# A change to a kernel

A Trainium2 kernel in Tile for eight cores. Each change is traced through the code before it is run; then its result is given, and at the end why.

## The inputs

From the reference program:

~~~python
kernel_name = 'mk_macaron_d1_jaxref_r4_0c7779'
~~~

The reference program's inputs, by name, type and shape, before any split over the cores:

~~~text
L0_attn_x: bfloat16 [4, 1024, 256]
L0_attn_W_dq: bfloat16 [256, 64]
L0_attn_W_uq: bfloat16 [64, 256]
L0_attn_W_dkv: bfloat16 [256, 64]
L0_attn_W_uk: bfloat16 [64, 256]
L0_attn_W_uv: bfloat16 [64, 256]
L0_attn_W_o: bfloat16 [256, 256]
L0_ffn_gate_weight: bfloat16 [8, 256]
L0_ffn_gate_up_proj: bfloat16 [8, 512, 256]
L0_ffn_down_proj: bfloat16 [8, 256, 256]
L0_ffn_similarity_matrix: bfloat16 [8, 8]
~~~

## The kernel

This version passes the check below.

~~~python
from collections import deque
import numpy as np
import concourse.bass as bass
from concourse import mybir
F16 = mybir.dt.float16
BF = mybir.dt.bfloat16
F32 = mybir.dt.float32
U32 = mybir.dt.uint32
ALU = mybir.AluOpType
ACT = mybir.ActivationFunctionType
AX = mybir.AxisListType
GROUPS = [list(range(8))]
BIG = 60000.0
def input_shard_spec():
    every = ("core_a", "core_b", "hbm")
    return {
        "L0_attn_x": (("core_a", "core_b"), None, None),
        "L0_ffn_gate_up_proj": (every, None, None),
        "L0_ffn_down_proj": (every, None, None),
    }
class K:
    pass
def load_consts(k):
    nc, cp = k.nc, k.cp
    g, d = k.ins["L0_ffn_gate_up_proj"], k.ins["L0_ffn_down_proj"]
    k.wg = k.wp.tile([128, 4, 256], BF, tag="wng", name="wg", bufs=4)
    nc.sync.dma_start(out=k.wg[:], in_=g[0].rearrange("(t p) h -> p t h", p=128))
    cst = np.zeros((128, 521), np.float16)
    cst[:, 0:128] = np.eye(128)
    cst[:, 256:264] = np.arange(8)
    cst[16::32, 264] = 1.0
    for q in range(64):
        cst[q, 265 + q : 521 : 64] = 1.0
    cc = cp.tile([128, 521], F16, name="cst")
    nc.scalar.dma_start(out=cc[:], in_=nc.inline_tensor(cst, name="c_cst")[:, :])
    pid = nc.partition_id()
    k.par = pid % 2
    k.bat = pid // 2
    x = k.ins["L0_attn_x"]
    k.x = cp.tile([128, 4, 256], BF, name="x")
    xv = x[0].rearrange("(t i p) d -> p i t d", t=4, i=128, p=2)
    nc.sync.dma_start(out=k.x[:, 0:2], in_=xv[bass.ds(k.par, 1), :, 0:2].squeeze(0))
    nc.scalar.dma_start(out=k.x[:, 2:4], in_=xv[bass.ds(k.par, 1), :, 2:4].squeeze(0))
    k.wd = k.wp.tile([128, 2, 256], BF, tag="wng", name="wd", bufs=4)
    k.mine = k.wp.tile([128, 3, 512], BF, tag="wng", name="mine", bufs=4)
    nc.sync.dma_start(out=k.wd[:], in_=d[0].rearrange("(t p) f -> p t f", p=128))
    k.id16 = cc[:, 0:128]
    k.sel = cc[:, 265:521]
    k.idb = cp.tile([128, 128], BF, name="idb")
    nc.vector.tensor_copy(k.idb[:], k.id16)
    k.mhalf = cp.tile([128, 4], F32, name="mhalf")
    nc.vector.memset(k.mhalf[:], -0.5)
    warm = cp.tile([128, 4], F32, name="warm")
    nc.scalar.activation(warm[:], k.mhalf[:], ACT.Silu)
    k.Vaug = cp.tile([128, 8, 16, 17], F16, name="Vaug")
    nc.vector.memset(k.Vaug[:, :, :, 16:17], 1.0)
    k.P = []
    for T in range(4):
        p = cp.tile([128, 8, 4, 128], F16, name=f"P{T}")
        nc.vector.memset(p[:, 0, :, 0:64], 0.0)
        k.P.append(p)
    k.KT = cp.tile([128, 4, 4, 1024], F16, name="KT")
    k.L = []
    for T in range(4):
        q = cp.tile([128, 128], F16, name=f"L{T}")
        nc.vector.memset(q[:], 0.0)
        k.L.append(q)
    k.Wuk = cp.tile([64, 16, 32], BF, name="Wukp")
    k.Wuq = cp.tile([128, 16, 32], BF, name="Wuqp")
    nc.vector.memset(k.Wuk[:], 0.0)
    nc.vector.memset(k.Wuq[:], 0.0)
    k.zero = cp.tile([128, 512], F16, name="zero")
    nc.vector.memset(k.zero[:], 0.0)
    gw = cp.tile([8, 256], BF, name="gw")
    nc.scalar.dma_start(out=gw[:], in_=k.ins["L0_ffn_gate_weight"][:, :])
    k.sim = cp.tile([8, 8], BF, name="sim")
    nc.sync.dma_start(out=k.sim[:], in_=k.ins["L0_ffn_similarity_matrix"][:, :])
    k.gw = gw
    k.wgT = [cp.tile([128, 8, 512], BF, name=f"wgT{i}") for i in range(2)]
    k.wdT = cp.tile([128, 8, 512], BF, name="wdT")
    k.cc = cc
    k.id32 = cp.tile([8, 8], F32, name="id32")
    nc.vector.tensor_copy(k.id32[:], k.id16[0:8, 0:8])
    k.iota8 = cp.tile([128, 8], F32, name="iota8")
    nc.vector.tensor_copy(k.iota8[:], cc[:, 256:264])
    k.kbias = cp.tile([128, 1], F32, name="kbias")
    nc.vector.tensor_copy(k.kbias[:], cc[:, 264:265])
    k.ones = cp.tile([128, 16], F16, name="ones")
    nc.vector.memset(k.ones[:], 1.0)
def gate_T(k):
    nc, cp = k.nc, k.cp
    mean = cp.tile([8, 1], F32, name="gmean")
    nc.vector.tensor_reduce(mean[:], k.gw[:], axis=AX.X, op=ALU.add)
    nc.vector.tensor_scalar(mean[:], mean[:], 1.0 / 256, None, ALU.mult)
    gc = cp.tile([8, 256], F32, name="gc")
    nc.vector.tensor_scalar(gc[:], k.gw[:], mean[:], None, ALU.subtract)
    gh = cp.tile([8, 2, 256], F16, name="gh")
    nc.vector.tensor_copy(gh[:, 0], gc[:])
    nc.vector.tensor_tensor(gh[:, 1], gc[:], gh[:, 0], ALU.subtract)
    k.gT = cp.tile([128, 2, 2, 8], F16, name="gT")
    gp = k.sm.tile([128, 2, 2, 8], F16, tag="sm", name="gp")
    for i in range(2):
        for hk in range(2):
            nc.tensor.transpose(gp[:, i, hk], gh[:, i, 128 * hk : 128 * hk + 128], k.id16[0:8, 0:8])
    nc.vector.tensor_copy(k.gT[:], gp[:])
def clear_keys(k):
    for T in range(4):
        for g in range(4):
            k.nc.gpsimd.memset(k.KT[:, T, g].bitcast(F32), 0.0)
def attn_consts(k):
    nc, cp = k.nc, k.cp
    m = np.zeros((2, 128, 640), np.float16)
    q, kk = np.arange(64)[:, None], np.arange(128)[None, :]
    for p in range(2):
        one = np.where(2 * (kk % 64) + kk // 64 > 2 * q + p, -BIG, 0.0).astype(np.float16)
        m[p, 0:64, 256:384] = one
        m[p, 0:64, 384:512] = -BIG
        m[p, 64:128, 384:512] = one
        m[p, :, 512:640] = np.tile(one, (2, 1))
    mk = cp.tile([128, 640], F16, name="mask")
    mt = nc.inline_tensor(m, name="c_mask")
    nc.sync.dma_start(out=mk[:], in_=mt[bass.ds(k.par, 1), :, :].squeeze(0))
    k.mrow = mk[:, 0:512]
    k.maskq = mk[:, 512:640]
    k.Wd = cp.tile([128, 2, 128], BF, name="Wdc")
    nc.gpsimd.dma_start(out=k.Wd[:, :, 0:64], in_=k.ins["L0_attn_W_dkv"].rearrange("(t p) c -> p t c", p=128))
    nc.gpsimd.dma_start(out=k.Wd[:, :, 64:128], in_=k.ins["L0_attn_W_dq"].rearrange("(t p) c -> p t c", p=128))
    wuk = cp.tile([64, 256], BF, name="wuk")
    wuq = cp.tile([128, 256], BF, name="wuq")
    k.wuv = cp.tile([64, 256], BF, name="wuv")
    nc.sync.dma_start(out=wuk[:], in_=k.ins["L0_attn_W_uk"][:, :])
    nc.sync.dma_start(out=wuq[64:128, :], in_=k.ins["L0_attn_W_uq"][:, :])
    nc.sync.dma_start(out=k.wuv[:], in_=k.ins["L0_attn_W_uv"][:, :])
    k.wo = cp.tile([128, 2, 256], BF, name="wo")
    nc.sync.dma_start(out=k.wo[:], in_=k.ins["L0_attn_W_o"].rearrange("(t p) c -> p t c", p=128))
    nc.gpsimd.tensor_copy(k.Wuk[:, :, 0:16], wuk.rearrange("p (h d) -> p h d", d=16))
    nc.gpsimd.tensor_scalar(
        k.Wuq[64:128, :, 0:16], wuq[64:128, :].rearrange("p (h d) -> p h d", d=16), 0.25, 1.0, ALU.mult, ALU.mult
    )
def send_weights(k, part):
    nc = k.nc
    pg = k.mm.tile([128, 2, 2, 128], BF, tag="mm", name="pg")
    for i in range(2):
        for j in range(2):
            src = k.wd[:, j] if part == 2 else k.wg[:, part + 2 * j]
            nc.tensor.transpose(pg[:, i, j], src[:, 128 * i : 128 * i + 128], k.idb[:])
    mine = k.mine[:, part]
    (nc.scalar.copy if part == 1 else nc.vector.tensor_copy)(mine, pg.rearrange("p i j q -> p (i j q)"))
    every = k.wdT if part == 2 else k.wgT[part]
    with k.tc.collective(replica_groups=GROUPS, shared_outs=[every[:]], sems=1) as cc:
        inc = cc.remote_dma_broadcast_einops(every[:], mine, remote_sem=cc.sems[0], repeat="R p f -> S p R f")
        cc.wait_inc(cc.sems[0], inc, acquire=[every[:]])
class LN:
    def __init__(self, k, src, ts):
        nc, wp = k.nc, k.wp
        self.k, n = k, len(ts)
        mv = wp.tile([128, 2, 2], F32, name="mv", bufs=2)
        for i, t in enumerate(ts):
            st = wp.tile([128, 6], F32, name="st", bufs=2)
            nc.vector.bn_stats(st[:], src[:, t])
            nc.vector.bn_aggr(mv[:, i], st[:])
        rs = self.rs = wp.tile([128, 2], F32, name="rs", bufs=2)
        ve = wp.tile([128, 2], F32, name="ve", bufs=2)
        nc.vector.tensor_scalar(ve[:, 0:n], mv[:, 0:n, 1], 1e-5, None, ALU.add)
        self.pow = nc.gpsimd.tensor_tensor(rs[:, 0:n], ve[:, 0:n], k.mhalf[:, 0:n], ALU.pow)
        self.xh = wp.tile([128, 2, 256], F16, name="xh", bufs=2)
        for i, t in enumerate(ts):
            nc.vector.tensor_scalar(
                self.xh[:, i], src[:, t], mv[:, i, 0:1], rs[:, i : i + 1], ALU.subtract, ALU.mult
            )
        self.n = n
    def high(self, copy=None, into=None):
        self.hi = transposed(self.k, self.xh[:, 0 : self.n], F16, "hT", copy, into)
        return self
def transposed(k, xh, dt, name, copy=None, into=None):
    nc, n = k.nc, xh.shape[1]
    pt = k.sm.tile([128, 2, 128 * n], dt, tag="sm", name="lnpt")
    if into is None:
        xT = k.wp.tile([128, 2, 256], dt, name=name, bufs=2)
        into = xT[:, :, 0 : 128 * n]
    for hk in range(2):
        for t in range(n):
            nc.tensor.transpose(
                pt[:, hk, 128 * t : 128 * t + 128],
                xh[:, t, 128 * hk : 128 * hk + 128],
                k.id16 if dt == F16 else k.idb[:],
            )
    (copy or nc.vector.tensor_copy)(into, pt[:])
    return into
class Route:
    def __init__(self, k, src, ts, W, oh):
        assert list(ts) == list(range(ts[0], ts[0] + len(ts)))
        self.k, self.src, self.n, self.W, self.oh = k, src, len(ts), W, oh
        self.sl = slice(ts[0], ts[0] + len(ts))
    def split(self, fast=False):
        k, nc, n = self.k, self.k.nc, self.n
        if self.src.dtype == BF:
            return
        x = self.src[:, self.sl]
        self.hl = k.wp.tile([128, 2, 2, 256], F16, name="hl", bufs=1)
        hi, lo = self.hl[:, 0, 0:n], self.hl[:, 1, 0:n]
        if fast:
            nc.scalar.copy(hi, x)
            nc.vector.tensor_tensor(lo, x, hi, ALU.subtract)
        else:
            nc.gpsimd.tensor_copy(hi, x)
            nc.gpsimd.tensor_tensor(lo, x, hi, ALU.subtract)
    def turn(self, copy=None):
        k = self.k
        if self.src.dtype == BF:
            self.xT = [transposed(k, self.src[:, self.sl], BF, "rT")]
        else:
            self.xT = [transposed(k, self.hl[:, i, 0 : self.n], F16, "rT", copy) for i in range(2)]
    def choose(self):
        k, nc, wp, n, oh = self.k, self.k.nc, self.k.wp, self.n, self.oh
        lg = k.sm.tile([128, n, 8], F32, tag="sm", name="lg")
        terms = [(x, i) for x in self.xT for i in range(2)]
        for t in range(n):
            i_mm = 0
            for xT, i in terms:
                for hk in range(2):
                    nc.tensor.matmul(
                        lg[:, t],
                        lhsT=xT[:, hk, 128 * t : 128 * t + 128],
                        rhs=k.gT[:, i, hk],
                        start=i_mm == 0,
                        stop=i_mm == 2 * len(terms) - 1,
                    )
                    i_mm += 1
        ls = wp.tile([128, n, 8], F32, name="ls", bufs=2)
        nc.vector.tensor_copy(ls[:], lg[:])
        mx = self.mx = wp.tile([128, n, 8], F32, name="mx8", bufs=2)
        ix = wp.tile([128, n, 8], U32, name="ix8", bufs=2)
        for t in range(n):
            nc.vector.max(mx[:, t], ls[:, t])
        for t in range(n):
            nc.vector.max_index(ix[:, t], mx[:, t], ls[:, t])
        ixf = self.ixf = wp.tile([128, n, 2], F32, name="ixf", bufs=2)
        nc.vector.tensor_copy(ixf[:], ix[:, :, 0:2])
        self.io = k.iota8.unsqueeze(1).to_broadcast([128, n, 8])
        nc.vector.tensor_tensor(
            oh[:, self.sl], self.io, ixf[:, :, 0:1].to_broadcast([128, n, 8]), ALU.is_equal
        )
    def weigh(self, rs, WT):
        k, nc, wp, n = self.k, self.k.nc, self.k.wp, self.n
        df = wp.tile([128, n], F32, name="df", bufs=2)
        nc.gpsimd.tensor_tensor(df[:], self.mx[:, :, 1], self.mx[:, :, 0], ALU.subtract)
        nc.gpsimd.tensor_tensor(df[:], df[:], rs[:, 0:n], ALU.mult)
        th = wp.tile([128, n], F32, name="rth", bufs=2)
        nc.scalar.activation(th[:], df[:], ACT.Tanh, scale=0.5)
        oh2 = wp.tile([128, n, 8], F32, name="oh2", bufs=2)
        nc.vector.tensor_tensor(oh2[:], self.io, self.ixf[:, :, 1:2].to_broadcast([128, n, 8]), ALU.is_equal)
        w12 = wp.tile([128, n, 2], F32, name="w12", bufs=2)
        nc.gpsimd.tensor_scalar(w12[:, :, 0], th[:], -1.0, 1.0, ALU.mult, ALU.add)
        nc.gpsimd.tensor_scalar(w12[:, :, 1], th[:], 1.0, None, ALU.add)
        dn = wp.tile([128, n], F32, name="dn", bufs=2)
        nc.gpsimd.tensor_tensor(dn[:], w12[:, :, 0], w12[:, :, 1], ALU.add)
        nc.gpsimd.tensor_scalar(dn[:], dn[:], 1e-12, None, ALU.max)
        nc.vector.reciprocal(dn[:], dn[:])
        nc.gpsimd.tensor_tensor(w12[:], w12[:], dn.unsqueeze(2).to_broadcast([128, n, 2]), ALU.mult)
        nc.gpsimd.tensor_tensor(oh2[:], oh2[:], w12[:, :, 1:2].to_broadcast([128, n, 8]), ALU.mult)
        wa = wp.tile([128, n, 8], F32, name="wa", bufs=2)
        nc.gpsimd.tensor_tensor(
            wa[:], self.oh[:, self.sl], w12[:, :, 0:1].to_broadcast([128, n, 8]), ALU.mult
        )
        self.end = nc.gpsimd.tensor_tensor(self.W[:, self.sl], wa[:], oh2[:], ALU.add)
        pw = k.sm.tile([8, n, 128], F16, tag="sm", name="pw")
        for t in range(n):
            nc.tensor.transpose(pw[:, t], self.W[:, self.sl.start + t], k.id16)
        nc.vector.tensor_copy(WT[:, 128 * self.sl.start : 128 * self.sl.stop], pw.rearrange("p t q -> p (t q)"))
def primary_exchange(k, oh, name):
    nc, wp = k.nc, k.wp
    pc = k.sm.tile([16, 4, 8], F32, tag="sm", name="pc")
    nc.tensor.matmul(pc[:], lhsT=k.ones[:], rhs=oh[:], start=True, stop=True)
    cnt = wp.tile([16, 8], F32, name=name + "cnt")
    nc.vector.tensor_reduce(cnt[:], pc.rearrange("p t e -> p e t"), axis=AX.X, op=ALU.add)
    allc = wp.tile([16, 8, 8], F32, name=name + "allc")
    with k.tc.collective(replica_groups=GROUPS, shared_outs=[allc[:]], sems=1) as cc:
        inc = cc.remote_dma_broadcast_einops(allc[:], cnt[:], remote_sem=cc.sems[0], repeat="R p f -> S p R f")
        cc.wait_inc(cc.sems[0], inc, acquire=[allc[:]])
    tot = wp.tile([8, 8], F32, name=name + "tot")
    nc.vector.tensor_reduce(tot[:], allc[0:8].rearrange("p r e -> p e r"), axis=AX.X, op=ALU.add)
    prim = wp.tile([8, 8], F32, name=name + "prim")
    nc.gpsimd.tensor_scalar(prim[:], tot[:], 0.5, None, ALU.is_gt)
    pen = wp.tile([8, 8], F32, name=name + "pen")
    nc.gpsimd.tensor_scalar(pen[:], prim[:], -1.0, 1e30, ALU.add, ALU.mult)
    sm = wp.tile([8, 8], F32, name=name + "sm")
    nc.gpsimd.tensor_tensor(sm[:], k.sim[:], prim[:], ALU.mult)
    nc.gpsimd.tensor_tensor(sm[:], sm[:], pen[:], ALU.add)
    bm = wp.tile([8, 8], F32, name=name + "bm")
    bi = wp.tile([8, 8], U32, name=name + "bi")
    nc.vector.max(bm[:], sm[:])
    nc.vector.max_index(bi[:], bm[:], sm[:])
    bj = wp.tile([8, 1], F32, name=name + "bj")
    nc.gpsimd.tensor_copy(bj[:], bi[:, 0:1])
    pself = wp.tile([8, 8], F32, name=name + "pself")
    nc.gpsimd.tensor_tensor(pself[:], prim[:], k.id32[:], ALU.mult)
    own = wp.tile([8, 1], F32, name=name + "own")
    nc.vector.tensor_reduce(own[:], pself[:], axis=AX.X, op=ALU.add)
    cond = wp.tile([8, 1], F32, name=name + "cond")
    nc.gpsimd.tensor_scalar(cond[:], bm[:, 0:1], 0.7, None, ALU.is_ge)
    nown = wp.tile([8, 1], F32, name=name + "nown")
    nc.gpsimd.tensor_scalar(nown[:], own[:], -1.0, -1.0, ALU.add, ALU.mult)
    nc.gpsimd.tensor_tensor(cond[:], cond[:], nown[:], ALU.mult)
    mj = wp.tile([8, 8], F32, name=name + "mj")
    nc.vector.scalar_tensor_tensor(mj[:], k.iota8[0:8, :], bj[:, 0:1], k.id32[:], ALU.is_equal, ALU.subtract)
    nc.vector.scalar_tensor_tensor(mj[:], mj[:], cond[:, 0:1], k.id32[:], ALU.mult, ALU.add)
    mb = wp.tile([8, 8], F16, name=name + "mb")
    nc.vector.tensor_scalar(mb[:], mj[:], 0.25, None, ALU.mult)
    return mb
def moe_gu(k, xT, hu, e, silu):
    nc, wp = k.nc, k.wp
    pool, tag = (k.ep, "e") if silu and e % 3 == 2 else (k.mm, "mm")
    p = [pool.tile([128, 512], F32, tag=tag, name=n) for n in ("g", "u")]
    for s in range(2):
        for fh in range(2):
            for hk in range(2):
                nc.tensor.matmul(
                    p[s][:, 256 * fh : 256 * fh + 256],
                    lhsT=k.wgT[fh][:, e, 256 * hk + 128 * s : 256 * hk + 128 * s + 128],
                    rhs=xT[:, hk, :],
                    start=hk == 0,
                    stop=hk == 1,
                )
    ho = hu[:, e].rearrange("p a b -> p (a b)")
    if silu == 2:
        sg = wp.tile([128, 2, 512], F16, tag="th", name="sgu", bufs=3)
        nc.scalar.activation(sg[:, 0], p[0][:], ACT.Silu)
        nc.scalar.activation(sg[:, 1], p[1][:], ACT.Copy, scale=2.0)
        nc.vector.tensor_tensor(ho, sg[:, 0], sg[:, 1], ALU.mult)
        return
    if silu:
        sg = wp.tile([128, 512], F32, name="th", bufs=3)
        nc.scalar.activation(sg[:], p[0][:], ACT.Silu)
        nc.vector.scalar_tensor_tensor(ho, sg[:], 2.0, p[1][:], ALU.mult, ALU.mult)
        return
    th = wp.tile([128, 512], F32, name="th", bufs=3)
    nc.scalar.activation(th[:], p[0][:], ACT.Tanh, scale=0.5)
    hg = wp.tile([128, 512], F32, name="hg", bufs=2)
    nc.vector.scalar_tensor_tensor(hg[:], th[:], 1.0, p[0][:], ALU.add, ALU.mult)
    nc.vector.tensor_tensor(ho, hg[:], p[1][:], ALU.mult)
def moe_gu_pair(k, xT, hu, e, fh):
    nc, wp = k.nc, k.wp
    pool, tag = (k.ep, "e") if e % 4 else (k.mm, "mm")
    p = [pool.tile([128, 2, 256], F32, tag=tag, name=n) for n in ("g", "u")]
    for s in range(2):
        for i in range(2):
            for hk in range(2):
                nc.tensor.matmul(
                    p[s][:, i],
                    lhsT=k.wgT[fh][:, e + i, 256 * hk + 128 * s : 256 * hk + 128 * s + 128],
                    rhs=xT[:, hk, :],
                    start=hk == 0,
                    stop=hk == 1,
                )
    sg = wp.tile([128, 2, 256], F32, tag="th", name="sg", bufs=3)
    nc.scalar.activation(sg[:], p[0][:], ACT.Silu)
    nc.vector.scalar_tensor_tensor(hu[:, e : e + 2, fh], sg[:], 2.0, p[1][:], ALU.mult, ALU.mult)
def moe_gu_half(k, xT, hu, e, i):
    nc, wp = k.nc, k.wp
    o = slice(128 * i, 128 * i + 128)
    p = k.mm.tile([128, 2, 256], F32, tag="mm", name="gu")
    for s in range(2):
        for fh in range(2):
            for hk in range(2):
                nc.tensor.matmul(
                    p[:, s, 128 * fh : 128 * fh + 128],
                    lhsT=k.wgT[fh][:, e, 256 * hk + 128 * s : 256 * hk + 128 * s + 128],
                    rhs=xT[:, hk, o],
                    start=hk == 0,
                    stop=hk == 1,
                )
    sg = wp.tile([128, 256], F32, tag="th", name="sg", bufs=3)
    nc.scalar.activation(sg[:], p[:, 0], ACT.Silu)
    nc.vector.scalar_tensor_tensor(
        hu[:, e, :, o],
        sg.rearrange("p (f t) -> p f t", f=2),
        2.0,
        p[:, 1].rearrange("p (f t) -> p f t", f=2),
        ALU.mult,
        ALU.mult,
    )
def moe_wb(k, mb, WT, c):
    nc, wp = k.nc, k.wp
    wb = wp.tile([128, 8, 256], F16, tag="wnd", name="wb", bufs=2)
    for q in (3, 0, 1, 2):
        pb = k.mm.tile([128, 2, 256], F32, tag="mm", name="pb")
        for i in range(2):
            nc.tensor.matmul(
                pb[:, i], lhsT=mb[:, 2 * q + i : 2 * q + i + 1].to_broadcast([8, 128]), rhs=WT[:, 256 * c : 256 * c + 256], start=True, stop=True
            )
        nc.scalar.copy(wb[:, 2 * q : 2 * q + 2], pb[:])
    return wb
def moe_hw(k, hu, wb, on_pool):
    nc, wp = k.nc, k.wp
    hw = [None] * 8
    for e in sorted(range(8), key=lambda e: e not in on_pool):
        hw[e] = wp.tile([128, 2, 256], F16, name=f"hw{e}", bufs=1)
        eng = nc.gpsimd if e in on_pool else nc.vector
        eng.tensor_tensor(hw[e][:], hu[:, e], wb[:, e].unsqueeze(1).to_broadcast([128, 2, 256]), ALU.mult)
    return hw
def moe_down(k, hw, i, out, res):
    nc = k.nc
    acc = k.sm.tile([128, 256], F32, tag="sm", name="acc")
    for e in range(8):
        for fk in range(2):
            nc.tensor.matmul(
                acc[:],
                lhsT=hw[e][:, fk, 128 * i : 128 * i + 128],
                rhs=k.wdT[:, e, 256 * fk : 256 * fk + 256],
                start=e == 0 and fk == 0,
                stop=e == 7 and fk == 1,
            )
        if e % 2:
            yield 0.5
    nc.vector.tensor_tensor(out, acc[:], res, ALU.add)
def project_c(k, ln, c, i, cT, copy):
    nc, n = k.nc, 128 * ln.n
    pc = k.sm.tile([128, 256], F32, tag="sm", name="pcT")
    for hk in range(2):
        nc.tensor.matmul(pc[:, 0:n], lhsT=k.Wd[:, hk], rhs=ln.hi[:, hk, :], start=hk == 0, stop=hk == 1)
    copy(cT[:, c, 128 * i : 128 * i + n], pc[:, 0:n])
def exchange_c(k, cT, c, crecv):
    with k.tc.collective(replica_groups=GROUPS, shared_outs=[crecv[:]], sems=1) as cc:
        inc = cc.remote_dma_broadcast_einops(
            crecv[:], cT[0:64, c], remote_sem=cc.sems[0], repeat="R p f -> S p R f"
        )
        cc.wait_inc(cc.sems[0], inc, acquire=[crecv[:]])
def build_kv(k, crecv, c):
    nc, wp = k.nc, k.wp
    kvx = wp.tile([64, 4, 2, 64], F16, name="kvx", bufs=2)
    rv = crecv.rearrange("p (b r) f -> p b r f", r=2)[:, bass.ds(k.bat, 1)].squeeze(1)
    nc.gpsimd.tensor_copy(
        kvx.rearrange("p j r t -> p r j t"), rv.rearrange("p r (j t) -> p r j t", t=64)
    )
    kf = kvx.rearrange("p j r t -> p (j r t)")
    kd = crecv.rearrange("p (b r) (j t) -> p b j r t", r=2, t=64)[:, bass.ds(k.bat, 1)].squeeze(1)
    kn = wp.tile([128, 4, 512], F16, tag="wng", name="kn", bufs=4)
    for T in range(4):
        pk = k.mm.tile([128, 512], F32, tag="mm", name="pk")
        nc.tensor.matmul(
            pk[:], lhsT=k.Wuk[:, 4 * T : 4 * T + 4].rearrange("p h d -> p (h d)"), rhs=kd, start=True, stop=True
        )
        if T > 1 and c == 0:
            nc.vector.tensor_scalar(kn[:, T], pk[:], k.kbias[:], None, ALU.add)
        else:
            nc.scalar.activation(kn[:, T], pk[:], ACT.Identity, bias=k.kbias[:])
        if T < 2 and c == 0:
            for g in range(4):
                r = slice(32 * g, 32 * g + 32)
                nc.vector.tensor_copy(k.KT[r, T, g, 0:512], kn[r, T])
        if T == 3:
            for g in range(4):
                r = slice(32 * g, 32 * g + 32)
                o = 0 if c else 2
                nc.sync.dma_start(out=k.KT[r, o:4, g, 512 * c : 512 * c + 512], in_=kn[r, o:4])
    yield
    for q in range(2):
        pv = k.mm.tile([128, 2, 256], F32, tag="mm", name="pv")
        for i in range(2):
            o = 256 * q + 128 * i
            nc.tensor.matmul(pv[:, i], lhsT=kf[:, o : o + 128], rhs=k.wuv[:], start=True, stop=True)
        i = 4 * c + 2 * q
        nc.scalar.copy(k.Vaug[:, i : i + 2, :, 0:16], pv.rearrange("p i (h d) -> p i h d", d=16))
def project_q(k, cT, J, Ts, stop):
    nc = k.nc
    c, o, n = J // 2, 128 * (J % 2), len(Ts)
    pq = k.mm.tile([128, n, 128], F32, tag="mm", name="pq")
    for x, T in enumerate(Ts):
        nc.tensor.matmul(
            pq[:, x],
            lhsT=k.Wuq[64:128, 4 * T : 4 * T + 4].rearrange("p h d -> p (h d)"),
            rhs=cT[64:128, c, o : o + 128],
            start=x == 0,
            stop=stop and x == n - 1,
            skip_group_check=True,
        )
    return pq
def queries(k, cT, J):
    pq = project_q(k, cT, J, range(4), True)
    Q = k.wp.tile([128, 4, 128], F16, name="Q1", bufs=2)
    k.nc.scalar.copy(Q[:], pq[:])
    return Q
def queries_max(k, cT, J, Ts):
    nc, n = k.nc, len(Ts)
    pq = project_q(k, cT, J, Ts, False)
    for x, T in enumerate(Ts):
        nc.tensor.matmul(pq[:, x], lhsT=k.L[T][:], rhs=k.id16, start=False, stop=x == n - 1, skip_group_check=True)
    Q = k.wp.tile([128, 2, 128], F16, name="Q2", bufs=2)
    nc.scalar.copy(Q[:, 0:n], pq[:])
    return Q
def row_max(k, Q, J, Ts):
    nc, wp = k.nc, k.wp
    n = (2 * J + 2) * 128
    for T in Ts:
        for g in range(4):
            mt = wp.tile([128, 1], F32, name="mt", bufs=4)
            for s in range(0, n, 512):
                w = min(512, n - s)
                whole = s + w == n
                ps = k.mm.tile([128, 512], F32, tag="mm", name="p1")
                nc.tensor.matmul(ps[:, 0:w], lhsT=Q[:, T], rhs=k.KT[:, T, g, s : s + w], start=True, stop=True)
                junk = wp.tile([128, 512], F16, name="junk", bufs=2)
                nc.vector.tensor_tensor_reduce(
                    out=junk[:, 0:w],
                    in0=ps[:, 0:w],
                    in1=k.mrow[:, 512 - w : 512] if whole else k.zero[:, 0:w],
                    scale=-1.0,
                    scalar=mt[:] if s else 3.0e38,
                    op0=ALU.add,
                    op1=ALU.min,
                    accum_out=k.L[T][:, 32 * g + 16 : 32 * g + 17] if whole else mt[:],
                )
                yield
def scores_exp(k, Q2, J, Ts):
    nc = k.nc
    for x, T in enumerate(Ts):
        for b in range(2 * J + 2):
            i = 2 * J + 1 - b
            lo = 64 if b == 0 else 0
            ps = k.ep.tile([128, 4, 128], F32, tag="e", name="p2")
            for g in range(4):
                nc.tensor.matmul(
                    ps[:, g, lo:128],
                    lhsT=k.KT[:, T, g, 128 * i : 128 * i + 128],
                    rhs=Q2[:, x, lo:128],
                    start=g == 0,
                    stop=b > 1 and g == 3,
                    skip_group_check=True,
                )
            if b < 2:
                nc.tensor.matmul(
                    ps[:, :, lo : lo + 64],
                    lhsT=k.maskq,
                    rhs=k.sel.rearrange("p (g n) -> p g n", g=4),
                    start=False,
                    stop=True,
                    skip_group_check=True,
                )
            nc.scalar.activation(k.P[T][:, b, :, lo:128], ps[:, :, lo:128], ACT.Exp)
            yield
def attn_out(k, J, Ts, at, aT, fast):
    nc, wp, n = k.nc, k.wp, len(Ts)
    av = k.sm.tile([128, 4 * n, 17], F32, tag="sm", name="av")
    for x, T in enumerate(Ts):
        for g in range(4):
            for b in range(2 * J + 2):
                nc.tensor.matmul(
                    av[:, 4 * x + g],
                    lhsT=k.P[T][:, b, g],
                    rhs=k.Vaug[:, 2 * J + 1 - b, 4 * T + g],
                    start=(x == 0 and g == 0 and b == 0),
                    stop=b == 2 * J + 1,
                    skip_group_check=True,
                )
    rc = wp.tile([128, 8, 1], F32, name="rc", bufs=2)
    nc.vector.reciprocal(rc[:, 0 : 4 * n], av[:, :, 16:17])
    nc.vector.tensor_tensor(
        at[:, Ts[0] : Ts[0] + n].rearrange("p t (g d) -> p (t g) d", d=16),
        av[:, :, 0:16],
        rc[:, 0 : 4 * n].to_broadcast([128, 4 * n, 16]),
        ALU.mult,
    )
    yield 0.6
    if Ts[-1] % 2:
        Tp = Ts[-1] // 2
        pt = k.sm.tile([128, 128], F16, tag="sm", name="atp")
        nc.tensor.transpose(pt[:], at[:, 2 * Tp : 2 * Tp + 2].rearrange("p t d -> p (t d)"), k.id16)
        (nc.vector.tensor_copy if fast else nc.scalar.copy)(aT[:, Tp], pt[:])
        yield 0.6
    if Ts[-1] == 3:
        po = k.sm.tile([128, 256], F32, tag="sm", name="po")
        for kt in range(2):
            nc.tensor.matmul(po[:], lhsT=aT[:, kt], rhs=k.wo[:, kt], start=kt == 0, stop=kt == 1)
        nc.vector.tensor_tensor(k.x2[:, J], po[:], k.x1[:, J], ALU.add)
        yield 0.6
def attention(k, cT, Q0, before, after, fill):
    order = (0, 1, 3, 2)
    stages = [(J, (2 * Tp, 2 * Tp + 1)) for J in order for Tp in range(2)]
    stages[-1:] = [(order[-1], (2,)), (order[-1], (3,))]
    ev = []
    def at(t, f):
        ev.append((t, len(ev), f))
    Q1, O, aT = {0: Q0}, {}, {}
    fifo = deque(fill)
    gens = {}
    def feed():
        try:
            return next(fifo[0])
        except StopIteration:
            fifo.popleft()
            return 0.0
    def adv(key):
        return lambda: next(gens[key])
    def ready(J):
        if J in before:
            need, f = before[J]
            while need():
                feed()
            return f
        return lambda: None
    def start(J, Ts):
        i = order.index(J)
        if Ts[0] == 2 and i + 1 < 4:
            ready(order[i + 1])()
            Q1[order[i + 1]] = queries(k, cT, order[i + 1])
        gens[("m", J, Ts)] = row_max(k, Q1[J], J, Ts)
    def start_exp(J, Ts):
        gens[("e", J, Ts)] = scores_exp(k, queries_max(k, cT, J, Ts), J, Ts)
    def out(J, Ts):
        if Ts[0] == 0:
            aT[J] = k.wp.tile([128, 2, 128], F16, name="aT", bufs=2)
            O[J] = k.wp.tile([128, 4, 64], F16, name="at", bufs=2)
        fast = (J, Ts) == stages[-1]
        g = attn_out(k, J, Ts, O[J], aT[J], fast)
        if fast:
            with k.tc.high_priority(2000):
                for _ in g:
                    pass
        else:
            next(g)
            fifo.append(g)
        if Ts[-1] == 3:
            fifo.extend(after.get(J, ()))
    t = 0.0
    ends = []
    for J, Ts in stages:
        at(t, lambda J=J, Ts=Ts: start(J, Ts))
        n = (2 * J + 2) * 128
        for _ in range(4 * len(Ts)):
            for s in range(0, n, 512):
                at(t + 0.001, adv(("m", J, Ts)))
                t += min(512, n - s) / 960 + 0.08
        ends.append(t)
    e = 0.0
    for s, (J, Ts) in enumerate(stages):
        n = (2 * J + 2) * len(Ts)
        e = max(e, ends[s] + 1.2)
        d = max(0.5, (ends[s + 1] - e) / n if s + 1 < len(stages) else 0.0)
        at(ends[s] + 0.5, lambda J=J, Ts=Ts: start_exp(J, Ts))
        for i in range(n):
            at(e + d * i, adv(("e", J, Ts)))
        e += d * n
        at(e + 0.5, lambda J=J, Ts=Ts: out(J, Ts))
    clock = 0.0
    for t, _, f in sorted(ev, key=lambda e: e[:2]):
        f()
        while fifo and clock <= t:
            clock = max(clock, t - 1.0) + feed()
    for g in list(fifo):
        for _ in g:
            pass
def store(k, ots, ts):
    nc, tc = k.nc, k.tc
    evs = [k.wp.tile([128, 8, 256], BF, tag="wng", name="ev", bufs=4) for _ in ts]
    with tc.collective(replica_groups=GROUPS, shared_outs=[ev[:] for ev in evs], sems=1) as cc:
        inc = 0
        for ev, ot in zip(evs, ots):
            inc += cc.remote_dma_broadcast_einops(ev[:], ot[:], remote_sem=cc.sems[0], repeat="R p f -> S p R f")
        cc.wait_inc(cc.sems[0], inc, acquire=[ev[:] for ev in evs])
    for ev, t in zip(evs, ts):
        eng = nc.sync if t % 2 == 0 else nc.scalar
        eng.dma_start(
            out=k.outs[0].rearrange("b (t i p) d -> t i b p d", t=4, i=128, p=2)[t],
            in_=ev.rearrange("i (b p) d -> i b p d", p=2),
        )
def kernel(tc, ins, outs):
    nc = tc.nc
    k = K()
    k.tc, k.nc, k.ins, k.outs = tc, nc, ins, outs
    PS = bass.MemoryType.PSUM
    with (
        tc.block(name="body", schedule_with_timeline_sim=True),
        tc.tile_pool(name="cp", bufs=1) as cp,
        tc.tile_pool(name="wp", bufs=1) as wp,
        tc.tile_pool(name="mmp", bufs=4, space=PS) as mm,
        tc.tile_pool(name="exp", bufs=2, space=PS) as ep,
        tc.tile_pool(name="smp", bufs=2, space=PS) as sm,
    ):
        k.cp, k.wp, k.mm, k.ep, k.sm = cp, wp, mm, ep, sm
        load_consts(k)
        k.x1 = cp.tile([128, 4, 256], F32, name="x1")
        k.x2 = cp.tile([128, 4, 256], F32, name="x2")
        cT = cp.tile([128, 2, 256], F16, name="cT")
        hu = [cp.tile([128, 8, 2, 256], F16, name=f"hu{c}") for c in range(2)]
        def router(n):
            oh = wp.tile([128, 4, 8], F16, name="onehot" + n)
            W = wp.tile([128, 4, 8], F16, name="W" + n)
            WT = wp.tile([8, 512], F16, name="WT" + n)
            return oh, W, WT
        oh, W, WT = router("1")
        for i in range(2):
            send_weights(k, i)
        ln = [LN(k, k.x, (0, 1)).high()]
        gate_T(k)
        rt = [Route(k, k.x, (2 * c, 2 * c + 1), W, oh) for c in range(2)]
        for r in rt:
            r.turn()
        for r in rt:
            r.choose()
        mb = primary_exchange(k, oh, "m")
        send_weights(k, 2)
        ln.append(LN(k, k.x, (2, 3)).high())
        for i in range(8):
            if i in (1, 2):
                rt[i - 1].weigh(ln[i - 1].rs, WT)
            moe_gu_pair(k, ln[0].hi, hu[0], 2 * (i % 4), i // 4)
        with tc.issue_after(rt[1].end.ins):
            attn_consts(k)
        def mid_steps(c):
            wb = moe_wb(k, mb, WT, c)
            yield 1.5
            hw = moe_hw(k, hu[c], wb, (0, 1, 6, 7) if c else (6, 7))
            yield 1.0
            yield 1.0
            for i in range(2):
                yield from moe_down(k, hw, i, k.x1[:, 2 * c + i], k.x[:, 2 * c + i])
                yield 0.4
            if c == 0:
                hT = wp.tile([128, 2, 256], F16, name="hT", bufs=2)
                for i in range(2):
                    la = LN(k, k.x1, (i,))
                    la.high(None, hT[:, :, 128 * i : 128 * i + 128])
                    project_c(k, la, c, i, cT, nc.vector.tensor_copy)
                crecv = cp.tile([64, 8, 256], F16, name=f"crecv{c}")
                exchange_c(k, cT, c, crecv)
                cr.append(crecv)
                return
            la = LN(k, k.x1, (2 * c, 2 * c + 1))
            yield 1.2
            yield 0.6
            la.high(nc.scalar.copy)
            yield 0.6
            project_c(k, la, c, 0, cT, nc.scalar.copy)
            crecv = cp.tile([64, 8, 256], F16, name=f"crecv{c}")
            exchange_c(k, cT, c, crecv)
            cr.append(crecv)
            yield 0.6
        cr = []
        for _ in mid_steps(0):
            pass
        with tc.issue_after(rt[1].end.ins):
            clear_keys(k)
        for e in range(8):
            if e == 6:
                Q0 = queries(k, cT, 0)
            moe_gu(k, ln[1].hi, hu[1], e, 2 if e < 4 else 1)
        kv = build_kv(k, cr[0], 0)
        next(kv)
        m1 = mid_steps(1)
        for _ in range(2):
            next(m1)
        list(kv)
        oh2, W2, WT2 = router("2")
        halves = [(0, 1), (2, 3)]
        h2 = [cp.tile([128, 2, 256], F16, name=f"h2{c}") for c in range(2)]
        def head2(ts):
            r = Route(k, k.x2, ts, W2, oh2)
            l = LN(k, k.x2, ts)
            r.split()
            yield 0.6
            yield 0.6
            o = 128 * (ts[0] % 2)
            l.high(nc.scalar.copy, h2[ts[0] // 2][:, :, o : o + 128 * len(ts)])
            yield 0.6
            yield 0.6
            r.turn(nc.scalar.copy)
            yield 0.6
            yield 0.6
            r.choose()
            yield 0.6
            yield 0.6
            yield 0.6
            yield 0.6
            r.weigh(l.rs, WT2)
            yield 0.6
        def gu_half(i):
            for e in range(8):
                moe_gu_half(k, h2[1], hu[1], e, i)
                yield 1.0
        def gu(c, es, silu):
            for e in es:
                moe_gu(k, h2[c][:], hu[c], e, silu)
                yield 2.0
        attention(
            k,
            cT,
            Q0,
            {3: (lambda: len(cr) < 2, lambda: list(build_kv(k, cr[1], 1)))},
            {1: [head2((0, 1))], 3: [head2((3,))], 2: [gu(0, range(5), False), gu(0, range(5, 8), True), gu_half(1)]},
            [m1],
        )
        with tc.high_priority(2000):
            r = Route(k, k.x2, (2,), W2, oh2)
            r.split(True)
            r.turn()
            r.choose()
            l = LN(k, k.x2, (2,))
            mb = primary_exchange(k, oh2, "m")
            l.high(None, h2[1][:, :, 0:128])
            r.weigh(l.rs, WT2)
        for _ in gu_half(0):
            pass
        for c in range(2):
            wb = moe_wb(k, mb, WT2, c)
            hw = moe_hw(k, hu[c], wb, (7,))
            ots = []
            for i, t in enumerate(halves[c]):
                ot = wp.tile([128, 256], BF, name="ot", bufs=4)
                list(moe_down(k, hw, i, ot[:], k.x2[:, t]))
                ots.append(ot)
                if c:
                    store(k, [ot], [t])
            if c == 0:
                store(k, ots, halves[c])
~~~

## The check

Each version is built for the chip and then run in the instruction-level simulator with its race detector on. The run must end, and the outputs must be finite and agree with the reference within bounds. A version can fail by a data race, a semaphore race, a deadlock, NaN or inf, wrong values, a read of memory that it has not written, or a refusal by the build. The simulator fills memory that was never written with NaN and refuses most reads of bytes that still belong to an earlier tile. Tile gives a tile its slot at its first write; tiles of one tag take their slots in the order in which the code first writes them, while other ready work may be reordered; a deadlock over slots is found when the kernel is built.

## Change 1, to the kernel above

~~~diff
--- before.py
+++ after.py
@@ -586,7 +586,7 @@
     gens = {}
     def feed():
         try:
-            return next(fifo[0])
+            return next(fifo[0]) or 0.0
         except StopIteration:
             fifo.popleft()
             return 0.0
@@ -602,7 +602,8 @@
     def start(J, Ts):
         i = order.index(J)
         if Ts[0] == 2 and i + 1 < 4:
-            ready(order[i + 1])()
+            if order[i + 1] not in before:
+                pass
             Q1[order[i + 1]] = queries(k, cT, order[i + 1])
         gens[("m", J, Ts)] = row_max(k, Q1[J], J, Ts)
     def start_exp(J, Ts):
@@ -626,6 +627,9 @@
     ends = []
     for J, Ts in stages:
         at(t, lambda J=J, Ts=Ts: start(J, Ts))
+        i = order.index(J)
+        if Ts[0] == 2 and i < 3 and order[i + 1] in before:
+            at(t + 0.6 * 8 * (J + 1) / 2 - 3.0, lambda J=order[i + 1]: ready(J)())
         n = (2 * J + 2) * 128
         for _ in range(4 * len(Ts)):
             for s in range(0, n, 512):
@@ -707,49 +711,71 @@
             moe_gu_pair(k, ln[0].hi, hu[0], 2 * (i % 4), i // 4)
         with tc.issue_after(rt[1].end.ins):
             attn_consts(k)
-        def mid_steps(c):
-            wb = moe_wb(k, mb, WT, c)
-            yield 1.5
-            hw = moe_hw(k, hu[c], wb, (0, 1, 6, 7) if c else (6, 7))
-            yield 1.0
-            yield 1.0
-            for i in range(2):
-                yield from moe_down(k, hw, i, k.x1[:, 2 * c + i], k.x[:, 2 * c + i])
-                yield 0.4
-            if c == 0:
-                hT = wp.tile([128, 2, 256], F16, name="hT", bufs=2)
-                for i in range(2):
-                    la = LN(k, k.x1, (i,))
-                    la.high(None, hT[:, :, 128 * i : 128 * i + 128])
-                    project_c(k, la, c, i, cT, nc.vector.tensor_copy)
-                crecv = cp.tile([64, 8, 256], F16, name=f"crecv{c}")
-                exchange_c(k, cT, c, crecv)
-                cr.append(crecv)
-                return
-            la = LN(k, k.x1, (2 * c, 2 * c + 1))
-            yield 1.2
-            yield 0.6
-            la.high(nc.scalar.copy)
-            yield 0.6
-            project_c(k, la, c, 0, cT, nc.scalar.copy)
+        cr = []
+        def exchanged(c):
             crecv = cp.tile([64, 8, 256], F16, name=f"crecv{c}")
             exchange_c(k, cT, c, crecv)
             cr.append(crecv)
-            yield 0.6
-        cr = []
-        for _ in mid_steps(0):
-            pass
+        wb = [moe_wb(k, mb, WT, 0)]
+        hw = moe_hw(k, hu[0], wb[0], (6, 7))
+        wb.append(moe_wb(k, mb, WT, 1))
+        for i in range(2):
+            list(moe_down(k, hw, i, k.x1[:, i], k.x[:, i]))
+        hT = wp.tile([128, 2, 256], F16, name="hT", bufs=2)
+        for i in range(2):
+            la = LN(k, k.x1, (i,))
+            la.high(None, hT[:, :, 128 * i : 128 * i + 128])
+            project_c(k, la, 0, i, cT, nc.vector.tensor_copy)
+        exchanged(0)
         with tc.issue_after(rt[1].end.ins):
             clear_keys(k)
-        for e in range(8):
-            if e == 6:
-                Q0 = queries(k, cT, 0)
-            moe_gu(k, ln[1].hi, hu[1], e, 2 if e < 4 else 1)
+        def second():
+            hw = [None] * 8
+            def weighted(e):
+                moe_gu(k, ln[1].hi, hu[1], e, 2 if e < 4 else 1)
+                hw[e] = wp.tile([128, 2, 256], F16, name=f"hw{e}", bufs=1)
+                nc.vector.tensor_tensor(
+                    hw[e][:], hu[1][:, e], wb[1][:, e].unsqueeze(1).to_broadcast([128, 2, 256]), ALU.mult
+                )
+            for e in range(6):
+                weighted(e)
+            acc = [k.sm.tile([128, 256], F32, tag="sm", name="acc") for _ in range(2)]
+            def down(e):
+                for i in range(2):
+                    for fk in range(2):
+                        nc.tensor.matmul(
+                            acc[i][:],
+                            lhsT=hw[e][:, fk, 128 * i : 128 * i + 128],
+                            rhs=k.wdT[:, e, 256 * fk : 256 * fk + 256],
+                            start=e == 0 and fk == 0,
+                            stop=e == 7 and fk == 1,
+                        )
+            for e in range(4):
+                down(e)
+            yield
+            weighted(6)
+            yield 1.5
+            down(4)
+            down(5)
+            yield 1.0
+            weighted(7)
+            yield 1.5
+            down(6)
+            down(7)
+            for i in range(2):
+                nc.vector.tensor_tensor(k.x1[:, 2 + i], acc[i][:], k.x[:, 2 + i], ALU.add)
+            yield 1.5
+            la = LN(k, k.x1, (2, 3))
+            yield 1.2
+            la.high(nc.scalar.copy)
+            yield 0.6
+            project_c(k, la, 1, 0, cT, nc.scalar.copy)
+            exchanged(1)
+            yield 0.6
+        m1 = second()
+        next(m1)
+        Q0 = queries(k, cT, 0)
         kv = build_kv(k, cr[0], 0)
-        next(kv)
-        m1 = mid_steps(1)
-        for _ in range(2):
-            next(m1)
         list(kv)
         oh2, W2, WT2 = router("2")
         halves = [(0, 1), (2, 3)]
~~~

### Trace

1. The diff, hunk by hunk.
 - `feed`: `next(fifo[0]) or 0.0` turns a yielded None into 0.0.
 - `start`: the call `ready(order[i + 1])()` is replaced by an `if ...: pass`.
 - Stage loop: a timed event now runs `ready(J)()`, which does `build_kv(k, cr[1], 1)`. It touches KT, Vaug and tags "mm" and "wng".
 - `mid_steps` is removed. Chunk 0 is written inline, with `wb` as a two-element list (tag "wnd", bufs=2).
 - `second()` replaces chunk 1. It interleaves `moe_gu`, the weighting (tags hw0..hw7, bufs=1) and the down matmuls, on two "sm" accumulators held across yields.
 - Q0 moves after `next(m1)`, and `list(kv)` runs in one go.

2. Names and closures. `weighted` reads `wb[1]` from the enclosing `kernel`, where the last loop rebinds `wb = moe_wb(k, mb, WT2, c)`. Could m1 read the rebound name? m1 is in `fill` and is drained inside `attention`, whose final `for g in list(fifo)` empties everything before that loop. `hw`, `acc` and `la` are local to `second`, and `i` is local to each function. `cr` and `cT` exist before `exchanged(0)`.

3. The two weight tiles. `wb[0]` and `wb[1]` are the first two tiles of "wnd", so both slots are taken and neither evicts the other. `moe_wb(k, mb, WT, 1)` reads WT columns 256:512, written by `rt[1].weigh(...)` at i == 2 of the earlier loop. Its `mb[:, e]` columns come from `primary_exchange`. The third "wnd" tile is written after attention, when `wb[0]` and `wb[1]` have had their last readers in code order. The pb tiles in "mm" are released by `nc.scalar.copy`, which needs only the free wb slot.

4. hw tiles. `moe_hw` for chunk 0 writes hw0..hw7, and `list(moe_down(...))` for i = 0, 1 reads them before `second` starts. With bufs=1, the new hw0 waits for the chunk-0 matmuls, all earlier in the code. Those need only the chunk-0 hw tiles, "sm" slots and wdT, so no later instruction is needed to release them. All eight products now run on VectorE: the operands are SBUF tiles from partition 0, with a broadcast second input as before, and so legal.

5. Two accumulators against two "sm" slots. `down(0)` writes acc[0] then acc[1], and both slots stay held until `nc.vector.tensor_tensor(k.x1[:, 2 + i], acc[i][:], ...)`. Does any other "sm" tile get its first write in between? `queries` uses "mm", `build_kv` uses "mm", and `moe_gu` uses "mm", or "e" for e = 2 and 5. `row_max` uses "mm" and `scores_exp` uses "e". The danger is `attn_out`'s `av`, which `out` writes directly through `next(g)` whatever m1 has reached. The event times decide.

6. Event times. J=0: 256/960 + 0.08 = 0.347 per trip, eight trips, so ends are 2.773 and 5.547. J=1: 0.613 per trip, so ends are 10.453 and 15.36. The first exp stage has 4 steps from 3.973 at d = 0.5, so e = 5.973 and the first `out` is at about 6.47.
 m1's feeds: at t=0 `weighted(6)`, clock 1.5; at about 1.73 `down(4)`, `down(5)`, clock 2.5; at about 2.77 `weighted(7)`, clock 4.0; at about 4.16 `down(6)`, `down(7)` and both adds, clock 5.5. The adds are therefore emitted before the first `av`. Then LN near 5.55 (clock 6.7), `la.high` near 6.77, and `project_c` and `exchanged(1)` near 7.39. The "sm" order is acc, acc, av, lnpt, pcT, and each release lies before the next need in code order.

7. Accumulation flags. acc[0] and acc[1] are separate tiles, and PSUM tiles are padded to a bank; 4 + 2 + 2 tiles make 8 banks. `start=e == 0 and fk == 0` is true once per acc, and `stop` is at e == 7, fk == 1. The Trainium skill's page on PSUM states that a first matmul clears has_written bits only over its own bank and quadrants. The matmuls running in between write other banks, so 16 products add into each acc intact.

8. Removed `ready` in `start`. At t = 10.453 `start(1, (2, 3))` calls `queries(k, cT, 3)`, which reads `cT[64:128, 1, 128:256]`. The removed call had forced chunk 1's exchange first. Is cT[:, 1] written by then? `project_c(k, la, 1, 0, cT, ...)` is emitted near t = 7.39 and covers 256 columns (ln.n = 2), so the write precedes the read in code and Tile tracks it.

9. The new event. Only J=1 with Ts[0] == 2 has `order[2] = 3` in `before`. The offset is 0.6·8·2/2 − 3.0 = 1.8, hence t = 12.253. The lambda binds J = 3 by default argument. `len(cr)` is already 2, so `feed` is not called on an empty deque. The first `row_max` for J=3 advances at 15.361, and its first key blocks, their scores and the Vaug reads all come later. So `build_kv(..., 1)` writes KT columns 512:1024 and Vaug 4..7 before any reader. J=1 stages read only columns 0:512 and Vaug 0..3.

10. "hT" has bufs=2: ln[0].hi, ln[1].hi, the chunk-0 hT, then `la.high`. The third waits for `moe_gu_pair`, all earlier. The fourth needs one of the two slots free: the chunk-0 hT is last read by the inline `project_c`, and ln[1].hi by `moe_gu` with e = 7, emitted at t of about 2.77, both before 6.77. The LN tiles (mv, rs, xh) keep their sequence. ln[0].rs and ln[1].rs were used by `weigh` before `second`.

11. Waiting on other cores. `build_kv(0)` reads cr[0] behind `cc.wait_inc(..., acquire=[crecv[:]])`; its "mm" tiles precede those of `weighted(6)`. The send for cr[0] depends only on chunk 0, which needs nothing from `second`. While both accs wait, no "sm" tile is needed on that path. Each crecv is its own cp tile, and the order exchange 0, exchange 1 is the same on every core.

12. Later buffers. hu[1] is rewritten by `gu_half(1)` after J=2's first events and long after m1 ends. x1[:, 2:4] is written before J=3 and J=2 read it in `attn_out`. Q0 reads cT[:, 0], filled by the inline `project_c` with i = 0, 1. The sums keep the same terms and expert order, and no tile has grown.

13. Weighing. The riskiest new access is the pair of accumulators filling "sm" across yields. It is closed by the adds being emitted near t = 4.16, against `av` at 6.47. The lost `ready` before `queries(3)` is closed by `project_c` near 7.39 against 10.453. No fault remains on the traced lines; a residual risk lies in the scheduler. The forecast is that the version passes.

Verdict before the run: it passes the check (chance of passing: 87 in 100).

### Result

The version passed the check.

## Why change 1 passed

A near version read memory that it had not written, or went out of bounds:

~~~text
concourse.bass_interp.WorkerFailure: Worker process crashed during simulation: 1 (exit code 1), 2 (exit code 1), 3 (exit code 1), 4 (exit code 1), 5 (exit code 1), 6 (exit code 1), 7 (exit code 1), 8 (exit code 1)
Worker 1 raised RuntimeError: Attempt to read data for sbuf tensor Vaug_133 (id: 14) accessed memory that's partially uninitialized
(The other workers' errors are in this exception's `raised`, and on stderr.)
~~~

From that version to this one:

~~~diff
--- before.py
+++ after.py
@@ -777,5 +777,5 @@
         Q0 = queries(k, cT, 0)
         kv = build_kv(k, cr[0], 0)
-        next(kv)
+        list(kv)
         oh2, W2, WT2 = router("2")
         halves = [(0, 1), (2, 3)]
@@ -815,5 +815,5 @@
             {3: (lambda: len(cr) < 2, lambda: list(build_kv(k, cr[1], 1)))},
             {1: [head2((0, 1))], 3: [head2((3,))], 2: [gu(0, range(5), False), gu(0, range(5, 8), True), gu_half(1)]},
-            [m1, kv],
+            [m1],
         )
         with tc.high_priority(2000):
~~~

The easiest place to break is the first value read. `attn_out` for J=0 reads `k.Vaug[:, 2 * J + 1 - b, 4 * T + g]`, blocks 1 and 0, and it is emitted by the `out` event at 6.473. Outside `build_kv` only the ones column `k.Vaug[:, :, :, 16:17]` is set. Columns 0:16 of blocks 0 to 3 come from the part of `build_kv(k, cr[0], 0)` after its bare `yield`. In this version `list(kv)` runs both parts before `attention` is called, so the write stands ahead of the read in code order and Tile makes the read wait.

The near version ran only `next(kv)`, the key part, and left the value part in the fill list `[m1, kv]` behind m1. By the printed schedule m1 ends and kv resumes at about 8.00, after `av` at 6.473. A read emitted before its write gets no dependency on it. That fits the message: `Vaug_133` "partially uninitialized", partial because the ones column was written. The message does not name the reading instruction, but the `av` matmul in `attn_out` is the only reader of `Vaug` in the printed code, and the one for J=0 is emitted first. The rule comes from the code's emission order and the checker's refusal of unwritten bytes.

The other risk, two accumulators filling tag "sm", closes because the adds are emitted at 4.161, before `av`.

The trace in hindsight. Steps 5, 6, 8 and 9 carried the forecast: the accumulators are released before `av`, and chunk 1's queries, keys and values are emitted before their readers. The decisive read was only half covered. Step 9 says "J=1 stages read only columns 0:512 and Vaug 0..3", but no step closes the write of blocks 0 to 3 before the first `av` with `list(kv)`; step 1 merely records that it runs in one go.

Step 6, "`la.high` near 6.77", is false, and step 10 repeats 6.77: the exp event at 5.547 + 1.2 = 6.747 already meets clock 6.7, so the value is 6.747. Nothing depends on it. The other numbers recount correctly. The pass settles step 13's scheduler doubt in the simulator only; no chip run is shown.

To carry over. When generators are reordered or put in a fill queue, compute when each deferred part is emitted and check that every write a read needs, including the part after a bare `yield`, precedes that read in code order.
